# Dense path, attention layer: order of the Vector engine's preparation around the neighbour-maximum step, with some line-length tidying

A Trainium2 kernel in raw Bass, reviewed for correctness before it was run.

## The reference

~~~python
import numpy as np
import jax
import jax.numpy as jnp
def _softmax(x, axis=-1):
    return jax.nn.softmax(x, axis=axis)
def _gelu(x):
    return jax.nn.gelu(x, approximate=True)
def _silu(x):
    return jax.nn.silu(x)
def _sigmoid(x):
    return jax.nn.sigmoid(x)
def _layernorm(x, axis=-1, eps=1e-05):
    m = jnp.mean(x, axis=axis, keepdims=True)
    v = jnp.var(x, axis=axis, keepdims=True)
    return (x - m) / jnp.sqrt(v + eps)
def _scatter_add(tgt, idx, src, axis=0):
    return tgt.at[idx].add(src)
def _segment_sum(src, seg, n):
    return jax.ops.segment_sum(src, seg, n)
kernel_name = 'mk_gnn_resnorm_d4_gnn_r32_c984d5'
def setup_inputs(seed: int=0):
    np.random.seed(seed)
    _w = jnp.asarray
    def _rec_inputs():
        import jax
        import jax.numpy as jnp
        _gk = jax.random.key(seed)
        x = -0.0009044 + 1 * jax.random.normal(jax.random.fold_in(_gk, 1), (3125, 32), jnp.float32)
        src = jax.random.randint(jax.random.fold_in(_gk, 2), (100000,), 0, 3125, jnp.int32)
        dst = jax.random.randint(jax.random.fold_in(_gk, 3), (100000,), 0, 3125, jnp.int32)
        _o = jnp.argsort(dst, stable=True)
        src = src[_o]
        dst = dst[_o]
        edge_type_86 = jax.random.randint(jax.random.fold_in(_gk, 13), (100000,), 0, 86, jnp.int32)
        return (x, src, dst, edge_type_86)
    x, src, dst, edge_type_86 = _rec_inputs()
    def _L0_gnn_setup():
        import jax, jax.numpy as jnp
        import numpy as np
        N_NODES = 50000
        N_EDGES = 25000
        INP_DIM = 32
        OUT_DIM = 32
        ATTN_DIM = 32
        NUM_RELS = 86
        NUM_BASES = 16
        GAMMA = 0.0
        key = jax.random.key(seed)
        ks = jax.random.split(key, 12)
        return {'h': jax.random.normal(ks[0], (N_NODES, INP_DIM), jnp.float32), 'weight': jax.random.normal(ks[1], (NUM_BASES, INP_DIM, OUT_DIM), jnp.float32), 'w_comp': jax.random.normal(ks[2], (NUM_RELS, NUM_BASES), jnp.float32), 'self_loop_weight': jax.random.normal(ks[3], (INP_DIM, OUT_DIM), jnp.float32), 'A1_w': jax.random.normal(ks[4], (ATTN_DIM, INP_DIM), jnp.float32), 'A1_b': jax.random.normal(ks[5], (ATTN_DIM,), jnp.float32), 'A2_w': jax.random.normal(ks[6], (ATTN_DIM, INP_DIM), jnp.float32), 'A2_b': jax.random.normal(ks[7], (ATTN_DIM,), jnp.float32), 'rel_emb': jax.random.normal(ks[8], (NUM_RELS, ATTN_DIM), jnp.float32), 'src': jax.random.randint(ks[9], (N_EDGES,), 0, N_NODES, jnp.int32), 'dst': jax.random.randint(ks[10], (N_EDGES,), 0, N_NODES, jnp.int32), 'etype': jax.random.randint(ks[11], (N_EDGES,), 0, NUM_RELS, jnp.int32)}
    _L0_gnn_all = _L0_gnn_setup()
    _L0_gnn_in = {k: v for k, v in _L0_gnn_all.items() if k in ('weight', 'w_comp', 'self_loop_weight', 'A1_w', 'A1_b', 'A2_w', 'A2_b', 'rel_emb')}
    del _L0_gnn_all
    def _L1_gnn_setup():
        import jax, jax.numpy as jnp
        import numpy as np
        N_NODES = 50000
        N_EDGES = 50000
        D_FEAT = 32
        key = jax.random.key(seed)
        kx, ke = jax.random.split(key)
        x = jax.random.normal(kx, (N_NODES, D_FEAT), dtype=jnp.float32)
        edge_index = jax.random.randint(ke, (2, N_EDGES), 0, N_NODES, dtype=jnp.int64)
        return {'x': x, 'edge_index': edge_index, 'num_nodes': N_NODES}
    _L1_gnn_all = _L1_gnn_setup()
    _L1_gnn_in = {k: v for k, v in _L1_gnn_all.items() if k in ()}
    del _L1_gnn_all
    def _L2_gnn_setup():
        import jax, jax.numpy as jnp
        import numpy as np
        N_NODES = 3125
        N_EDGES = 50000
        DIM1 = 32
        LEAKY_SLOPE = 0.01
        key = jax.random.key(seed)
        k1, k2, k3, k4 = jax.random.split(key, 4)
        h = jax.random.normal(k1, (N_NODES, DIM1), dtype=jnp.float32)
        attn_w = jax.random.normal(k2, (2 * DIM1,), dtype=jnp.float32) * (1.0 / np.sqrt(2 * DIM1))
        src = jax.random.randint(k3, (N_EDGES,), 0, N_NODES, dtype=jnp.int32)
        dst = jax.random.randint(k4, (N_EDGES,), 0, N_NODES, dtype=jnp.int32)
        return {'h': h, 'attn_w': attn_w, 'src': src, 'dst': dst}
    _L2_gnn_all = _L2_gnn_setup()
    _L2_gnn_in = {k: v for k, v in _L2_gnn_all.items() if k in ('attn_w',)}
    del _L2_gnn_all
    def _L3_gnn_setup():
        import jax, jax.numpy as jnp
        import numpy as np
        N_NODES = 3125
        N_EDGES = 50000
        D_FEAT = 32
        K = 10
        ALPHA = 0.1
        key = jax.random.key(seed)
        k1, k2, k3 = jax.random.split(key, 3)
        feat = jax.random.normal(k1, (N_NODES, D_FEAT), dtype=jnp.float32)
        src = jax.random.randint(k2, (N_EDGES,), 0, N_NODES, dtype=jnp.int64)
        dst = jax.random.randint(k3, (N_EDGES,), 0, N_NODES, dtype=jnp.int64)
        return {'feat': feat, 'src': src, 'dst': dst}
    _L3_gnn_all = _L3_gnn_setup()
    _L3_gnn_in = {k: v for k, v in _L3_gnn_all.items() if k in ()}
    del _L3_gnn_all
    return {'x': x, 'src': src, 'dst': dst, 'edge_type_86': edge_type_86, 'L0_gnn_weight': _L0_gnn_in['weight'], 'L0_gnn_w_comp': _L0_gnn_in['w_comp'], 'L0_gnn_self_loop_weight': _L0_gnn_in['self_loop_weight'], 'L0_gnn_A1_w': _L0_gnn_in['A1_w'], 'L0_gnn_A1_b': _L0_gnn_in['A1_b'], 'L0_gnn_A2_w': _L0_gnn_in['A2_w'], 'L0_gnn_A2_b': _L0_gnn_in['A2_b'], 'L0_gnn_rel_emb': _L0_gnn_in['rel_emb'], 'L2_gnn_attn_w': _L2_gnn_in['attn_w']}
def reference(x, src, dst, edge_type_86, L0_gnn_weight, L0_gnn_w_comp, L0_gnn_self_loop_weight, L0_gnn_A1_w, L0_gnn_A1_b, L0_gnn_A2_w, L0_gnn_A2_b, L0_gnn_rel_emb, L2_gnn_attn_w):
    import jax
    import jax.numpy as jnp
    def _L0_gnn_ref(h, weight, w_comp, self_loop_weight, A1_w, A1_b, A2_w, A2_b, rel_emb, src, dst, etype):
        import jax, jax.numpy as jnp
        import numpy as np
        N_NODES = 50000
        N_EDGES = 25000
        INP_DIM = 32
        OUT_DIM = 32
        ATTN_DIM = 32
        NUM_RELS = 86
        NUM_BASES = 16
        GAMMA = 0.0
        E = src.shape[0]
        N = h.shape[0]
        x = h[src]
        y = h[dst]
        c = w_comp[etype]
        xb = jnp.einsum('ei,bio->ebo', x, weight)
        msg = jnp.einsum('eb,ebo->eo', c, xb)
        x_hat = x @ A1_w.T + A1_b
        y_hat = y @ A2_w.T + A2_b + rel_emb[etype]
        scale = jnp.sqrt(jnp.asarray(INP_DIM, h.dtype))
        a = jnp.tanh(jax.nn.relu(jnp.sum(x_hat * y_hat, axis=-1) / scale))
        a = jnp.where(a > GAMMA, a, jnp.zeros_like(a))
        nei = jax.ops.segment_sum(a[:, None] * msg, dst, num_segments=N)
        last_e = jax.ops.segment_max(jnp.arange(E, dtype=jnp.int32), dst, num_segments=N)
        last_e = jnp.clip(last_e, 0, E - 1)
        curr = h[src[last_e]] @ self_loop_weight
        in_deg = jax.ops.segment_sum(jnp.ones((E,), h.dtype), dst, num_segments=N)
        h_new = jnp.where((in_deg > 0)[:, None], nei + curr, jnp.zeros_like(nei))
        return jax.nn.relu(h_new)
    def _L1_gnn_ref(x, edge_index, num_nodes):
        import jax, jax.numpy as jnp
        import numpy as np
        N_NODES = 50000
        N_EDGES = 50000
        D_FEAT = 32
        src = edge_index[0]
        dst = edge_index[1]
        msgs = x[src]
        out = jax.ops.segment_sum(msgs, dst, num_segments=num_nodes)
        return out
    def _L2_gnn_ref(h, attn_w, src, dst):
        import jax, jax.numpy as jnp
        import numpy as np
        N_NODES = 3125
        N_EDGES = 50000
        DIM1 = 32
        LEAKY_SLOPE = 0.01
        N, d = h.shape
        s_src = h @ attn_w[:d]
        s_dst = h @ attn_w[d:]
        e = s_src[src] + s_dst[dst]
        e = jnp.where(e >= 0, e, LEAKY_SLOPE * e)
        m = jax.ops.segment_max(e, dst, num_segments=N)
        ex = jnp.exp(e - m[dst])
        denom = jax.ops.segment_sum(ex, dst, num_segments=N)
        alpha = ex / denom[dst]
        out = jax.ops.segment_sum(h[src] * alpha[:, None], dst, num_segments=N)
        return out
    def _L3_gnn_ref(feat, src, dst):
        import jax, jax.numpy as jnp
        import numpy as np
        N_NODES = 3125
        N_EDGES = 50000
        D_FEAT = 32
        K = 10
        ALPHA = 0.1
        n = feat.shape[0]
        ones = jnp.ones(src.shape[0], dtype=feat.dtype)
        out_deg = jax.ops.segment_sum(ones, src, num_segments=n)
        in_deg = jax.ops.segment_sum(ones, dst, num_segments=n)
        src_norm = jnp.clip(out_deg, 1.0, None) ** (-0.5)
        dst_norm = jnp.clip(in_deg, 1.0, None) ** (-0.5)
        feat0 = feat
        def step(f, _):
            f = f * src_norm[:, None]
            agg = jax.ops.segment_sum(f[src], dst, num_segments=n)
            f = agg * dst_norm[:, None]
            f = (1.0 - ALPHA) * f + ALPHA * feat0
            return (f, None)
        feat, _ = jax.lax.scan(step, feat, None, length=K)
        return feat
    edge_index = jnp.stack([src, dst])
    x = _layernorm(x + _L0_gnn_ref(x, L0_gnn_weight, L0_gnn_w_comp, L0_gnn_self_loop_weight, L0_gnn_A1_w, L0_gnn_A1_b, L0_gnn_A2_w, L0_gnn_A2_b, L0_gnn_rel_emb, src, dst, edge_type_86), axis=-1)
    x = _layernorm(x + _L1_gnn_ref(x, edge_index, 3125), axis=-1)
    x = _layernorm(x + _L2_gnn_ref(x, L2_gnn_attn_w, src, dst), axis=-1)
    x = _layernorm(x + _L3_gnn_ref(x, src, dst), axis=-1)
    return x
_drawn_inputs = setup_inputs
def setup_inputs(seed=0):
    import zlib
    import numpy as np
    out = dict(_drawn_inputs(seed))
    spreads = {}
    factors = {}
    for name, (base, spread) in spreads.items():
        noise = np.random.default_rng([zlib.crc32(name.encode()), seed]).standard_normal(out[name].shape)
        drawn = base * np.exp(spread * noise) if base else spread * noise
        out[name] = jnp.asarray(drawn.astype(out[name].dtype))
    for name, factor in factors.items():
        out[name] = (out[name] * factor).astype(out[name].dtype)
    return out
~~~

## The kernel before

This version passed the check below.

Parts that the change does not touch are left out, as marked.

~~~python
from contextlib import ExitStack
from math import sqrt
import concourse.bass as bass
from concourse import mybir
F32, I32 = mybir.dt.float32, mybir.dt.int32
BF16, F16, FP8, U8 = mybir.dt.bfloat16, mybir.dt.float16, mybir.dt.float8e4, mybir.dt.uint8
ALU, ACT, AX = mybir.AluOpType, mybir.ActivationFunctionType, mybir.AxisListType
P = 128
NODES, FEAT = 3125, 32
BLOCKS = -(-NODES // P)
NODES_PAD = BLOCKS * P
EDGES = 100000
TILES = -(-EDGES // P)
RELS, BASES = 86, 16
ROW = 64
BANK = 512
CHUNKS = [(c, min(BANK, NODES - c)) for c in range(0, NODES, BANK)]
PER_BANK = BANK // ROW
STEPS, ALPHA = 10, 0.1
SLOPE, EPS = 0.01, 1e-5
FAR = 1e30
REL_ROW = FEAT + FEAT * FEAT
EDGE_COLS = 4
GROUP = 16
GROUPS = -(-NODES // GROUP)
SLOTS = 5
WINDOW = SLOTS * P
PART = 7
UNROLL = 2 * PART
TURNS = GROUPS // UNROLL
AHEAD = 2
SPAN = PART * GROUP
COLS = GROUPS * GROUP
WINDOWS = GROUPS + PART
RUN = 20
ROWS_CHECKED = 125
PER_ROW = EDGES // ROWS_CHECKED
RUNS = PER_ROW // RUN
EDGES_PAD = -(-(EDGES + WINDOW) // P) * P
NOWHERE = NODES_PAD - 1
assert NOWHERE >= (GROUPS + AHEAD) * GROUP
ROWS_BY_SCALAR = 3
PAIRS = BLOCKS * GROUP
assert TURNS * UNROLL == GROUPS and PAIRS <= BANK and WINDOW % RUN == 0
MIXES = BASES + 1
REL_COLS = FEAT + BASES
MIXES_AT_ONCE = 4
MIX_STEPS = -(-MIXES // MIXES_AT_ONCE)
DST_AT = 96
SIDE = DST_AT + GROUP
ADJ_MAX = 16
P_REL, P_SUM, P_MAX, P_SOFT, P_OUTDEG, P_PROP = range(6)
ROWS_GATHERED = {P_REL: 3, P_SUM: 1, P_MAX: 2, P_SOFT: 2, P_OUTDEG: 0, P_PROP: 1}
SUM_COLS = {P_REL: FEAT, P_SUM: FEAT + 1, P_SOFT: FEAT + 1, P_OUTDEG: 1, P_PROP: FEAT}
# ... lines 55 to 88 left out
def gnn(nc, x_pad, edges, weight, w_comp, w_comp_t, self_loop, a1_t, a2_t, rel_emb, attn_w, out):
    ctx = ExitStack()
    with ctx:
        def sb(name, shape, dt=F32):
            return ctx.enter_context(nc.sbuf_tensor(name, shape, dt))
        def sem(name):
            return ctx.enter_context(nc.semaphore(name))
        feat_table = nc.dram_tensor("feat_table", [NODES_PAD, ROW], F32, kind="Internal").ap()
        dst_table = nc.dram_tensor("dst_table", [NODES_PAD, FEAT], F32, kind="Internal").ap()
        dst_parts = nc.dram_tensor("dst_parts", [NODES_PAD + P, 3 * FEAT], BF16, kind="Internal").ap()
        rel_table = nc.dram_tensor("rel_table", [RELS, REL_ROW], F32, kind="Internal").ap()
# ... lines 100 to 102 left out
        dst_rows = sb("dst_rows", [P, BLOCKS, FEAT])
        agg = sb("agg", [P, BLOCKS, FEAT + 1])
        work = sb("work", [P, BLOCKS, FEAT])
        stat = sb("stat", [P, 4, BLOCKS])
        src_norm = sb("src_norm", [P, BLOCKS])
        dst_norm = sb("dst_norm", [P, BLOCKS])
        aggT_parts = sb("aggT", [FEAT + 1, SPAN + COLS])
        aggT = aggT_parts[:, SPAN:SPAN + COLS]
        a12 = sb("a12", [FEAT + 1, 2 * FEAT])
        wc = sb("wc", [BASES, RELS])
# ... lines 113 to 128 left out
        ADJ_WORDS = -(-BLOCKS * COLS // 4)
# ... lines 130 to 143 left out
        ARENA = 21650
# ... lines 145 to 173 left out
        squares = sweep.cut(2 * PAIRS, BF16).rearrange("p (h v) -> p h v", h=2)
        turn_fp8 = sweep.cut(2 * BLOCKS * SPAN, FP8)
        turn_adj = turn_fp8.rearrange("p (h b n) -> p h b n", h=2, b=BLOCKS)
        turn_bytes = turn_fp8.bitcast(U8).rearrange("p (h b n) -> p h b n", h=2, b=BLOCKS)
        square_sums = sweep.cut(GROUPS + 1)
        COUNTS, TURNED, FETCHED, MIXED, MOVED = [bank * BANK for bank in (0, 2, 4, 5, 7)]
# ... lines 180 to 185 left out
        src_count = dense.cut(BLOCKS)
        s_src, s_src_small, s_dst, s_max, level = [dense.cut(BLOCKS) for _ in range(5)]
        spread_of = dense.cut(4)
        keep_at = dense.at
# ... lines 190 to 193 left out
        top = dense.cut(NODES)
        dense.at = shared_at
        PIECES = [(0, 2 * BANK), (2 * BANK, 2 * BANK), (4 * BANK, NODES - 4 * BANK)]
        EXP_BUFFERS = 4
        exps = dense.cut(EXP_BUFFERS * 2 * PIECES[-1][1]).rearrange("p (s e c) -> p s e c", s=EXP_BUFFERS, e=2)
        def exp_pieces():
            for n in range(BLOCKS * len(PIECES)):
                yield (n, n % EXP_BUFFERS, n // len(PIECES)) + PIECES[n % len(PIECES)]
        ps = ctx.enter_context(nc.psum_tensor("ps", [P, 8 * BANK], F32))
        def ps_block(b, cols, n=P, first_bank=0):
            at = first_bank * BANK + b * ROW
            return ps[0:n, at:at + cols]
        def ps_blocks(cols, b0, b1, n=P):
            return ps[0:n, b0 * ROW:b1 * ROW].rearrange("p (b c) -> p b c", c=ROW)[:, :, 0:cols]
        RUNS_AT = 7 * BANK
        inputs_loaded = sem("inputs_loaded")
        constants_made = sem("constants_made")
        cleared = sem("cleared")
        side_loaded = sem("side_loaded")
        vector_steps = sem("vector_steps")
        xT_out, xT_ready = sem("xT_out"), sem("xT_ready")
        projected = sem("projected")
        parts_split, parts_stored = sem("parts_split"), sem("parts_stored")
        dst_rows_made = sem("dst_rows_made")
        rows_made, rows_stored = sem("rows_made"), sem("rows_stored")
        runs_counted, runs_summed = sem("runs_counted"), sem("runs_summed")
        flag_ready = sem("flag_ready")
        window_in = [sem(f"window_in_{u}") for u in range(UNROLL)]
        gathered = [sem(f"gathered_{u}") for u in range(UNROLL)]
        side_in = [sem(f"side_in_{h}") for h in range(2)]
        side_hot_ready, side_hotT_out, side_hotT_copied = sem("side_hot_ready"), sem("side_hotT_out"), sem("side_hotT_copied")
        decoded = sem("decoded")
        row_distances, row_hot_ready = sem("row_distances"), sem("row_hot_ready")
        pairs_ready, pairs_used, adj_copied = sem("pairs_ready"), sem("pairs_used"), sem("adj_copied")
        per_edge_out, per_edge_copied = sem("per_edge_out"), sem("per_edge_copied")
        score_ready, weight_ready = sem("score_ready"), sem("weight_ready")
        mixed_ready, mixed_used, sumsT_copied = sem("mixed_ready"), sem("mixed_used"), sem("sumsT_copied")
        moved_out, moved_copied, adj_moved = sem("moved_out"), sem("moved_copied"), sem("adj_moved")
        sync_turns, tensor_turns = sem("sync_turns"), sem("tensor_turns")
        sweep_steps, scalar_turns = sem("sweep_steps"), sem("scalar_turns")
        flags_counted, flags_summed = sem("flags_counted"), sem("flags_summed")
        dense_steps = sem("dense_steps")
        layer_sums, layer_nodes, layer_copied = sem("layer_sums"), sem("layer_nodes"), sem("layer_copied")
        d_root_in, d_root_out = sem("d_root_in"), sem("d_root_out")
        parts_ready, chunk_out, chunk_copied = sem("parts_ready"), sem("chunk_out"), sem("chunk_copied")
        fold_out, fold_taken = sem("fold_out"), sem("fold_taken")
        degree_out = sem("degree_out")
        range_in, range_out = sem("range_in"), sem("range_out")
        d_top_ready, d_top_out = sem("d_top_ready"), sem("d_top_out")
        level_ready, diag1_ready, diag2_ready = sem("level_ready"), sem("diag1_ready"), sem("diag2_ready")
        row1_out, row2_out, row1_copied, row2_copied = sem("row1_out"), sem("row2_out"), sem("row1_copied"), sem("row2_copied")
        larger_ready = sem("larger_ready")
        exps_ready, soft_ready, soft_used = sem("exps_ready"), sem("soft_ready"), sem("soft_used")
        general_steps = sem("general_steps")
        turns, vector_turns = sem("turns"), sem("vector_turns")
        general_made = sem("general_made")
        embedding_in = sem("embedding_in")
        relations_out = sem("relations_out")
        table_ready = [sem(f"table_ready_{p}") for p in range(6)]
        table_stored = sem("table_stored")
        edge_in = sem("edge_in")
        rows_in = [sem(f"rows_in_{p}") for p in range(6)]
        rows_in_cleared = sem("rows_in_cleared")
        score_out, weight_out = sem("score_out"), sem("weight_out")
        tile_ready = sem("tile_ready")
        tile_done = sem("tile_done")
        sums_out, sums_copied, nodes_out = sem("sums_out"), sem("sums_copied"), sem("nodes_out")
        top_ready, top_out, top_copied = sem("top_ready"), sem("top_out"), sem("top_copied")
        last_ready, last_in = sem("last_ready"), sem("last_in")
        lastT_out, lastT_ready, current_out = sem("lastT_out"), sem("lastT_ready"), sem("current_out")
        root_in, root_out = sem("root_in"), sem("root_out")
        result_ready, stored = sem("result_ready"), sem("stored")
        LOADS = 16
        CONSTANTS = 8
        serial = {p: p * TILES for p in range(6)}
        summed = [p for p in range(6) if p != P_MAX]
        nth_sum = {p: n + 1 for n, p in enumerate(summed)}
        TABLES = {P_REL: 2, P_SUM: 3, P_MAX: 5, P_SOFT: 6, P_OUTDEG: 6, P_PROP: 7}
        def either(eng, if_sorted, if_counted, otherwise):
            eng.wait_ge(flag_ready, 1)
            with eng.If(eng.value_load(flags[0:1, 0:1], min_val=0, max_val=1) == 0):
# ... lines 275 to 282 left out
        def _(sp):
# ... lines 284 to 303 left out
            def run_sweep():
                sp.wait_ge(parts_stored, 32)
                def load_part(first, h, turn):
                    for n in range(PART):
                        at = sp.value_load(window_at[0:1, bass.ds(first + n, 1)], min_val=0, max_val=EDGES)
                        if turn is not None:
                            sp.wait_ge(score_ready, turn * UNROLL + (h * PART + n + 1))
                            sp.sem_inc(sync_turns, 1)
                        sp.dma_start(window[:, h * PART + n].rearrange("p k c -> p (k c)"),
                                     edges[bass.ds(at, WINDOW), :].rearrange("(p k) c -> p (k c)", p=P))\
                          .then_inc(window_in[h * PART + n], 16)
                    if turn is not None:
# ... lines 316 to 319 left out
                    for n in range(PART):
                        sp.dma_start(side[DST_AT:SIDE, h * PART + n, :, 0:FEAT],
                                     dst_parts[bass.ds((first + n) * GROUP, GROUP), :]
                                     .rearrange("d (j f) -> d j f", j=3)).then_inc(side_in[h], 16)
                load_part(0, 0, None)
# ... lines 325 to 331 left out
            def run_general():
# ... lines 333 to 335 left out
                def load_tiles(base):
                    with sp.Fori(0, TILES) as t:
                        sp.wait_ge(tile_done, t + (base + 1))
                        sp.dma_start(edge[:], edges[bass.ds(t * P, P), :]).then_inc(edge_in, 16)
                for p in range(P_PROP):
                    sp.wait_ge(table_ready[p], 1)
# ... lines 342 to 357 left out
        def _(pool):
            def numbers(to, pattern, base, step):
                pool.iota(to, pattern=pattern, base=base, channel_multiplier=step,
                          allow_small_or_imprecise_dtypes=True).then_inc(constants_made, 1)
            numbers(first_dst[:], [[GROUP, WINDOWS]], 0, 0)
# ... lines 363 to 368 left out
            for m in (ident, ident_bf):
                pool.affine_select(out=m[:], in_=m[:], compare_op=ALU.not_equal, fill=1.0, base=0,
                                   pattern=[[-1, P]], channel_multiplier=1).then_inc(constants_made, 1)
            def gather(to, table, index, done):
                pool.indirect_dma_start(to, None, table, bass.IndirectOffsetOnAxis(ap=index, axis=0)).then_inc(done, 16)
            def hold():
                pool.sem_inc(turns, 1)
# ... lines 376 to 385 left out
            def run_dense():
                pool.wait_ge(range_in, 1)
                pool.partition_all_reduce(spread_of[:, 1:2], spread_of[:, 0:1], P, bass.bass_isa.ReduceOp.max)\
                    .then_inc(range_out, 1)
            def run_general():
# ... lines 391 to 424 left out
        def _(pe):
# ... lines 426 to 441 left out
            def run_sweep():
                for s, n in ((pairs_used, 2), (mixed_used, UNROLL), (per_edge_out, UNROLL), (moved_out, 1)):
                    pe.sem_inc(s, n)
                def transpose_side(i, u):
                    pe.wait_ge(side_hot_ready, i * UNROLL + (u + 1))
                    pe.wait_ge(side_hotT_copied, i * UNROLL + (u + 1))
                    for k in range(SLOTS):
                        mm = nc.tensor.matmul(ps[0:SIDE, TURNED + k * P:TURNED + (k + 1) * P],
                                              side_hot[:, u % UNROLL, k, :], ident_bf[:], start=True, stop=True)
                    mm.then_inc(side_hotT_out, 1)
                def fetch_per_edge(i, u):
                    pe.wait_ge(side_hotT_copied, i * UNROLL + (u + 2))
                    s, turn = u % UNROLL, i + u // UNROLL
                    if s % PART == 0:
# ... lines 456 to 509 left out
            def run_dense():
# ... lines 511 to 517 left out
                def fold_chunk(c, before, parity):
# ... lines 519 to 527 left out
                    mm.then_inc(fold_out, 1)
                def neighbour_sum(before, half):
                    early = 5 * 4
                    order = [(0, 0, early), (1, 0, early), (0, early, BLOCKS), (1, early, BLOCKS)]
# ... lines 532 to 557 left out
                for at, w in CHUNKS:
                    pe.wait_ge(diag1_ready, -(-(at + w) // P))
                    nc.tensor.matmul(ps[:, at:at + w], ones[:], diag1[:, at:at + w], start=True, stop=True)\
                      .then_inc(row1_out, 1)
                for c, (at, w) in enumerate(CHUNKS):
                    pe.wait_ge(row1_copied, c + 1)
                    pe.wait_ge(diag2_ready, -(-(at + w) // P))
                    nc.tensor.matmul(ps[:, at:at + w], ones[:], diag2[:, at:at + w], start=True, stop=True)\
                      .then_inc(row2_out, 1)
                pe.wait_ge(row2_copied, len(CHUNKS))
                for nth, buf, b, at, w in exp_pieces():
                    pe.wait_ge(soft_ready, nth + 1)
                    for c in range(0, w, BANK):
                        cw = min(BANK, w - c)
                        mm = nc.tensor.matmul(ps[0:FEAT + 1, at + c:at + c + cw], agg[:, b, :],
                                              exps[:, buf, 1, c:c + cw], start=(b == 0), stop=(b == BLOCKS - 1))
                    mm.then_inc(soft_used, 1)
# ... lines 575 to 637 left out
        def _(act):
            a = nc.scalar
            act.wait_ge(inputs_loaded, 16 * LOADS)
            a.copy(rows[:, :, 0:FEAT], x[:])
            for nth, c in enumerate(range(0, NODES_PAD, BANK)):
                w = min(BANK, NODES_PAD - c)
                act.wait_ge(xT_out, nth + 1)
                a.copy(xT[0:FEAT, c:c + w], ps[0:FEAT, c:c + w]).then_inc(xT_ready, 1)
            for nth, b in enumerate(range(0, BLOCKS, PER_BANK)):
                e = min(b + PER_BANK, BLOCKS)
                act.wait_ge(projected, nth + 1)
                last_rows = a.copy(rows[:, b:e, FEAT:ROW], ps_blocks(FEAT, b, e))
                last_dst = a.copy(dst_rows[:, b:e, :], ps_blocks(ROW, b, e)[:, :, FEAT:ROW])
            last_rows.then_inc(rows_made, 1)
            last_dst.then_inc(dst_rows_made, 1)
            def run_sweep():
                for s, n in ((side_hotT_copied, 1), (adj_copied, 2), (per_edge_copied, 1), (sumsT_copied, 2),
                             (moved_copied, 1), (adj_moved, 2), (row_hot_ready, 1)):
                    act.sem_inc(s, n)
# ... lines 657 to 668 left out
                def copy_side(i, u):
                    act.wait_ge(side_hotT_out, i * UNROLL + (u + 1))
                    act.wait_ge(per_edge_out, i * UNROLL + (u + UNROLL - 1))
                    a.copy(side_hotT[:, u % 2, :], ps[0:SIDE, TURNED:TURNED + WINDOW]).then_inc(side_hotT_copied, 1)
                def copy_per_edge(i, u):
                    act.wait_ge(per_edge_out, i * UNROLL + (u + UNROLL + 1))
                    act.wait_ge(mixed_ready, i * UNROLL + max(u, 1))
                    a.copy(per_edge[:, u % 2].rearrange("p k c -> p (k c)"),
                           ps[:, FETCHED:FETCHED + SLOTS * REL_COLS]).then_inc(per_edge_copied, 1)
                def copy_adj(i, u):
                    s, turn = u % UNROLL, i + u // UNROLL
                    if s % PART == 0:
                        act.wait_ge(adj_moved, turn * 2 + (s // PART + 1))
                    act.wait_ge(pairs_used, i * UNROLL + (u + 3))
                    act.wait_ge(adj_copied, i * UNROLL + (u + 1))
                    act.sem_inc(scalar_turns, 1)
                    at = COUNTS + u % 2 * BANK
                    a.activation(squares[:, u % 2, :], ps[:, at:at + PAIRS], ACT.Square,
                                 accum_out=square_sums[:, bass.ds(i * UNROLL + u, 1)])
                    d0 = s % PART * GROUP
                    a.activation(turn_adj[:, s // PART, :, d0:d0 + GROUP],
                                 ps[:, at:at + PAIRS].rearrange("p (b d) -> p b d", d=GROUP), ACT.Copy,
                                 saturate=False).then_inc(adj_copied, 1)
                def copy_sums(i, u):
                    act.wait_ge(mixed_used, i * UNROLL + (u + UNROLL + 1))
                    if u % PART == 0:
                        act.wait_ge(moved_out, i * 2 + (u // PART + 1))
                    at = MIXED + u % 2 * BANK
                    a.copy(sumsT[:, u * GROUP:(u + 1) * GROUP, :].rearrange("p d m -> p (d m)"),
                           ps[:, at:at + GROUP * MIXES]).then_inc(sumsT_copied, 1)
                def move_adj(i, h):
                    act.wait_ge(adj_copied, i * UNROLL + (h * PART + PART + 2))
                    act.sem_inc(scalar_turns, 1)
                    a.activation(adj_bytes[:, :, bass.ds(i * (2 * SPAN) + h * SPAN, SPAN)], turn_bytes[:, h],
                                 ACT.Copy).then_inc(adj_moved, 1)
                def move_sums(i, h):
                    act.wait_ge(moved_out, i * 2 + (h + 3))
                    act.sem_inc(scalar_turns, 1)
                    a.copy(aggT_parts[0:FEAT, bass.ds(i * (2 * SPAN) + (h + 1) * SPAN, SPAN)], ps[0:FEAT, MOVED:MOVED + SPAN])\
                     .then_inc(moved_copied, 1)
                make_rows(0, 0)
                copy_side(0, 0)
                make_rows(0, 1)
                copy_side(0, 1)
                copy_per_edge(0, 0)
                copy_adj(0, 0)
                with act.Fori(0, TURNS) as i:
                    for u in range(UNROLL):
                        act.wait_ge(score_ready, i * UNROLL + (UNROLL + u + 1))
                        a.activation(weight_e[:, u, :], score[:, u, :], ACT.Tanh, scale=1.0 / sqrt(FEAT))\
                         .then_inc(weight_ready, 1)
                        copy_per_edge(i, u + 1)
                        copy_side(i, u + 2)
                        make_rows(i, u + 2)
                        if u % PART == PART - 1:
                            move_adj(i, u // PART)
                        copy_adj(i, u + 1)
                        copy_sums(i, u)
                        if u % PART == MIX_STEPS + 1:
                            move_sums(i, u // PART - 1)
                move_sums(TURNS, -1)
            def run_dense():
                def root(nth):
                    act.wait_ge(d_root_in, nth)
                    a.activation(stat[:, 2, :], stat[:, 1, :], ACT.Sqrt, bias=eps[:], scale=1.0 / FEAT)\
                     .then_inc(d_root_out, 1)
                def copy_chunks(before, first=False, half=0):
                    for c, (at, w) in enumerate(CHUNKS):
                        act.wait_ge(chunk_out, before + (c + 1))
                        if not (first and c < 2):
                            act.wait_ge(fold_out, before + (c - 1))
                        a.copy(chunkT[:, (c + half * len(CHUNKS)) % 2, 0:w],
                               ps[0:3 * FEAT + 1, c % 4 * BANK:c % 4 * BANK + w]).then_inc(chunk_copied, 1)
                root(1)
# ... lines 743 to 752 left out
                for c, (at, w) in enumerate(CHUNKS):
                    act.wait_ge(row1_out, c + 1)
                    a.copy(row1[:, at:at + w], ps[:, at:at + w]).then_inc(row1_copied, 1)
                act.wait_ge(row2_copied, len(CHUNKS))
                for nth, buf, b, at, w in exp_pieces():
                    if nth >= EXP_BUFFERS:
                        act.wait_ge(soft_used, nth - EXP_BUFFERS + 1)
                    a.activation(exps[:, buf, 0, 0:w], row1[:, at:at + w], ACT.Exp, bias=s_src[:, b:b + 1])
                    a.activation(exps[:, buf, 1, 0:w], row2[:, at:at + w], ACT.Exp, bias=s_src_small[:, b:b + 1])\
                     .then_inc(exps_ready, 1)
                root(3)
# ... lines 764 to 766 left out
                with act.Fori(0, STEPS // 2) as s:
                    copy_chunks(s * (2 * len(CHUNKS)) + len(CHUNKS), half=0)
                    copy_chunks(s * (2 * len(CHUNKS)) + 2 * len(CHUNKS), half=1)
                root(5)
            def run_general():
# ... lines 772 to 793 left out
        def _(dve):
# ... lines 795 to 805 left out
            def norm_end(link):
                link(v.reciprocal(stat[:, 3, :], stat[:, 2, :]))
                link(v.tensor_tensor(x[:], x[:], spread(stat[:, 3, :], FEAT), ALU.mult))
            def split(link, whole, rest, to):
                link(v.tensor_copy(to[0], whole))
                link(v.tensor_tensor(rest, whole, to[0], ALU.subtract))
                link(v.tensor_copy(to[1], rest))
                link(v.tensor_tensor(to[2], rest, to[1], ALU.subtract))
            v.memset(rel_side[:], 0.0).then_inc(cleared, 1)
            for tile, value in ((agg, 0.0), (eps, EPS), (stat, 0.0), (ones, 1.0), (flag_parts, 0.0)):
                link(v.memset(tile[:], value))
            link(v.memset(xT[FEAT:FEAT + 1, :], 1.0))
# ... lines 818 to 850 left out
            def run_sweep():
# ... lines 852 to 856 left out
                link(v.memset(square_sums, 0.0))
                link(v.memset(sumsT[:, SPAN:2 * SPAN, :], 0.0))
                dve.sem_inc(score_ready, UNROLL)
                dve.sem_inc(mixed_ready, 1)
                def decode(i, h):
# ... lines 862 to 869 left out
                    step(v.tensor_tensor(coeff[:, own, :, BASES], dst, after, ALU.not_equal))
                    step(v.tensor_tensor(off, dst, first_dst[:, bass.ds(i * UNROLL + h * PART, PART)].unsqueeze(2)
                                         .to_broadcast([P, PART, SLOTS]), ALU.subtract))
                    chain.wait()
# ... lines 874 to 889 left out
                def make_side(i, u):
                    s = u % UNROLL
                    n = [P, SLOTS, DST_AT]
                    v.tensor_tensor(side_hot[:, s, :, 0:DST_AT], row_no[:, 0:DST_AT].unsqueeze(1).to_broadcast(n),
                                    rel_f[:, s, :].unsqueeze(2).to_broadcast(n), ALU.is_equal)\
                     .then_inc(side_hot_ready, 1)
                def make_pairs(i, u):
                    s, h = u % UNROLL, u % 2
# ... lines 898 to 919 left out
                DECODE_STEPS = 12
# ... lines 921 to 947 left out
            def run_dense():
# ... lines 949 to 955 left out
                def to_agg(cols, nth):
                    dve.wait_ge(layer_nodes, nth)
                    for b in range(0, BLOCKS - 1, PER_BANK):
                        link(v.tensor_copy(agg[:, b:b + PER_BANK, 0:cols], ps_blocks(cols, b, b + PER_BANK)))
                    n = rows_of(BLOCKS - 1)
                    link(v.tensor_copy(agg[0:n, BLOCKS - 1:BLOCKS, 0:cols], ps_blocks(cols, BLOCKS - 1, BLOCKS, n)))
                def chunk_blocks(c):
                    b0 = CHUNKS[c][0] // P
                    return b0, min(b0 + 4, BLOCKS), P if c + 1 < len(CHUNKS) else rows_of(BLOCKS - 1)
                def folded(c, parity, cols):
                    b0, b1, n = chunk_blocks(c)
                    at = (4 + parity) * BANK
                    return ps[0:n, at:at + (b1 - b0) * ROW].rearrange("p (b c) -> p b c", c=ROW)[:, :, 0:cols]
                def split_nodes(half, b0, b1, n, whole, rest):
                    split(link, whole, rest, [parts[0:n, half, b0:b1, j * FEAT:(j + 1) * FEAT] for j in range(3)])
                    dve.sem_inc(parts_ready, 1)
                dve.sem_inc(layer_copied, len(CHUNKS))
                link(v.memset(parts, 0.0))
                link(v.memset(parts[:, :, :, 3 * FEAT:3 * FEAT + 1], 1.0))
                link(v.memset(fold, 0.0))
                for q in range(0, 3 * FEAT, FEAT):
                    link(v.tensor_copy(fold[q:q + FEAT, 0:FEAT], ident[q:q + FEAT, q:q + FEAT]))
                link(v.memset(fold[3 * FEAT:3 * FEAT + 1, FEAT:FEAT + 1], 1.0))
                to_agg(FEAT, 1)
                link(v.tensor_scalar(work[:], agg[:, :, 0:FEAT], 0.0, None, ALU.max))
                link(v.tensor_tensor(x[:], x[:], work[:], ALU.add))
                layer_norm(1)
                for c in range(len(CHUNKS)):
                    b0, b1, _ = chunk_blocks(c)
                    split_nodes(1, b0, b1, P, x[:, b0:b1, :], work[:, b0:b1, :])
                for c in range(len(CHUNKS)):
                    b0, b1, n = chunk_blocks(c)
                    dve.wait_ge(fold_out, c + 1)
                    link(v.tensor_copy(agg[0:n, b0:b1, :], folded(c, (c + len(CHUNKS)) % 2, FEAT + 1)))
                    dve.sem_inc(fold_taken, 1)
                link(v.tensor_scalar(dst_norm[:], agg[:, :, FEAT], 1.0, None, ALU.max))
                link(v.tensor_tensor(x[:], x[:], agg[:, :, 0:FEAT], ALU.add))
                layer_norm(2)
                for half, to in ((0, s_src), (1, s_dst)):
                    w = attn[:, half * FEAT:(half + 1) * FEAT].unsqueeze(1).to_broadcast([P, BLOCKS, FEAT])
                    link(v.tensor_tensor(work[:], x[:], w, ALU.mult))
                    link(v.tensor_reduce(to, work[:], AX.X, ALU.add))
                link(v.tensor_reduce(spread_of[:, 0:1], s_src, AX.X, ALU.max, apply_absolute_value=True))
                dve.sem_inc(range_in, 1)
                link(v.tensor_scalar(s_src_small, s_src, SLOPE, None, ALU.mult))
                link(v.tensor_copy(agg[:, :, 0:FEAT], x[:]))
                link(v.memset(agg[:, :, FEAT:FEAT + 1], 1.0))
                dve.wait_ge(range_out, 1)
                link(v.tensor_scalar(spread_of[:, 2:3], spread_of[:, 1:2], 1e-30, 4.0, ALU.max, ALU.mult))
                link(v.reciprocal(spread_of[:, 3:4], spread_of[:, 2:3]))
                link(v.tensor_scalar(s_max, s_src, spread_of[:, 3:4], 0.75, ALU.mult, ALU.add))
                link(v.tensor_scalar(top, adj[:, 0, 0:NODES], s_max[:, 0:1], None, ALU.min))
                for b in range(1, BLOCKS):
                    link(v.scalar_tensor_tensor(out=top, in0=adj[:, b, 0:NODES], scalar=s_max[:, b:b + 1], in1=top,
                                                op0=ALU.min, op1=ALU.max))
                dve.sem_inc(d_top_ready, 1)
                for c in range(len(CHUNKS)):
                    b0, b1, n = chunk_blocks(c)
                    dve.wait_ge(d_top_out, c + 1)
                    link(v.tensor_reduce(s_max[0:n, b0:b1], ps[0:n, b0 * P:b1 * P].rearrange("p (b c) -> p b c", c=P),
                                         AX.X, ALU.max))
                link(v.tensor_scalar(s_max, s_max, -0.75, spread_of[:, 2:3], ALU.add, ALU.mult))
                link(v.tensor_tensor(s_max, s_max, s_dst, ALU.add))
                link(v.scalar_tensor_tensor(out=s_max, in0=s_max, scalar=SLOPE, in1=s_max, op0=ALU.mult, op1=ALU.max))
                link(v.tensor_tensor(level, s_dst, s_max, ALU.subtract))
                dve.sem_inc(level_ready, 1)
                link(v.scalar_tensor_tensor(out=s_dst, in0=s_dst, scalar=SLOPE, in1=s_max, op0=ALU.mult,
                                            op1=ALU.subtract))
                for b in range(BLOCKS):
                    v.tensor_scalar(diag2[:, b * P:(b + 1) * P], ident[:], s_dst[:, b:b + 1], None, ALU.mult)\
                     .then_inc(diag2_ready, 1)
                for c, (at, w) in enumerate(CHUNKS):
                    dve.wait_ge(row2_out, c + 1)
                    v.tensor_copy(row2[:, at:at + w], ps[:, at:at + w]).then_inc(row2_copied, 1)
                def mask(nth, buf, b, at, w):
                    dve.wait_ge(larger_ready, nth + 1)
                    v.scalar_tensor_tensor(out=exps[:, buf, 1, 0:w], in0=exps[:, buf, 0, 0:w], scalar=1.0,
                                           in1=adj[:, b, at:at + w], op0=ALU.min, op1=ALU.mult)\
                     .then_inc(soft_ready, 1)
                before = None
                for piece in exp_pieces():
                    nth, buf, b, at, w = piece
                    dve.wait_ge(exps_ready, nth + 1)
                    v.tensor_tensor(exps[:, buf, 0, 0:w], exps[:, buf, 0, 0:w], exps[:, buf, 1, 0:w], ALU.max)\
                     .then_inc(larger_ready, 1)
                    if before:
                        mask(*before)
# ... lines 1043 to 1047 left out
                to_agg(FEAT + 1, 2)
                link(v.tensor_scalar(stat[:, 0, :], agg[:, :, FEAT], 1e-30, None, ALU.max))
                link(v.reciprocal(stat[:, 1, :], stat[:, 0, :]))
                link(v.tensor_tensor(work[:], agg[:, :, 0:FEAT], spread(stat[:, 1, :], FEAT), ALU.mult))
                link(v.tensor_tensor(x[:], x[:], work[:], ALU.add))
                layer_norm(3)
# ... lines 1054 to 1063 left out
                for c in range(len(CHUNKS)):
                    b0, b1, _ = chunk_blocks(c)
                    split_nodes(0, b0, b1, P, work[:, b0:b1, :], fresh[:, 0, 0:b1 - b0, :])
                def propagate(before, half):
                    for c in range(len(CHUNKS)):
                        b0, b1, n = chunk_blocks(c)
                        per_node = [n, b1 - b0, FEAT]
                        new, scaled, rest = work[0:n, b0:b1, :], fresh[0:n, 0, 0:b1 - b0, :], fresh[0:n, 1, 0:b1 - b0, :]
                        dve.wait_ge(fold_out, before + (c + 1))
                        link(v.tensor_tensor(new, folded(c, (c + half * len(CHUNKS)) % 2, FEAT),
                                             dst_norm[0:n, b0:b1].unsqueeze(2).to_broadcast(per_node), ALU.mult))
                        dve.sem_inc(fold_taken, 1)
                        link(v.tensor_tensor(new, new, x0[0:n, b0:b1, :], ALU.add))
                        link(v.tensor_tensor(scaled, new, src_norm[0:n, b0:b1].unsqueeze(2).to_broadcast(per_node),
                                             ALU.mult))
                        split_nodes(1 - half, b0, b1, n, scaled, rest)
                with dve.Fori(0, STEPS // 2) as s:
                    chain.enter(s, STEPS // 2, 2 * 7 * len(CHUNKS))
# ... lines 1082 to 1087 left out
            def run_general():
# ... lines 1089 to 1095 left out
                def sums_to_nodes(p, nth):
# ... lines 1097 to 1102 left out
                    for b in range(0, BLOCKS, PER_BANK):
                        e = min(b + PER_BANK, BLOCKS - 1)
                        if e > b:
                            link(v.tensor_copy(agg[:, b:e, 0:cols], ps_blocks(cols, b, e)))
                    n = rows_of(BLOCKS - 1)
                    link(v.tensor_copy(agg[0:n, BLOCKS - 1:BLOCKS, 0:cols], ps_blocks(cols, BLOCKS - 1, BLOCKS, n)))
                def top_to_nodes(nth):
                    dve.sem_inc(top_ready, 1)
# ... lines 1111 to 1121 left out
                link(v.memset(stat[:], 0.0))
                link(v.memset(agg[:], 0.0))
                dve.wait_ge(general_made, 2)
                dve.wait_ge(embedding_in, 16)
# ... lines 1126 to 1251 left out
                PER_STEP = 3 * TILES + len(CHUNKS) + 4 + 3
# ... lines 1253 to 1273 left out
def kernel(**inputs):
# ... lines 1275 to 1300 left out
    aps = {k: nc.dram_tensor(k, a.shape, mybir.dt.from_np(a.dtype), kind="ExternalInput").ap()
           for k, a in arrays.items()}
    out = nc.dram_tensor("out", [NODES_PAD, FEAT], F32, kind="ExternalOutput").ap()
# ... lines 1304 to 1307 left out
~~~

## The change

The change shortens the Vector engine's path to the neighbour-maximum table `top`. Only the source scores and their spread are needed for it, so the destination scores, the scaled source scores and the node matrix in `agg` move behind `dve.sem_inc(d_top_ready, 1)`. There they can overlap the TensorE work on `top`. The per-half score code becomes the helper `own_scores`, and three overlong lines are split.

~~~diff
--- before.py
+++ after.py
@@ -220,9 +220,10 @@
         flag_ready = sem("flag_ready")
         window_in = [sem(f"window_in_{u}") for u in range(UNROLL)]
         gathered = [sem(f"gathered_{u}") for u in range(UNROLL)]
         side_in = [sem(f"side_in_{h}") for h in range(2)]
-        side_hot_ready, side_hotT_out, side_hotT_copied = sem("side_hot_ready"), sem("side_hotT_out"), sem("side_hotT_copied")
+        side_hot_ready, side_hotT_out = sem("side_hot_ready"), sem("side_hotT_out")
+        side_hotT_copied = sem("side_hotT_copied")
         decoded = sem("decoded")
         row_distances, row_hot_ready = sem("row_distances"), sem("row_hot_ready")
         pairs_ready, pairs_used, adj_copied = sem("pairs_ready"), sem("pairs_used"), sem("adj_copied")
         per_edge_out, per_edge_copied = sem("per_edge_out"), sem("per_edge_copied")
@@ -240,9 +241,10 @@
         degree_out = sem("degree_out")
         range_in, range_out = sem("range_in"), sem("range_out")
         d_top_ready, d_top_out = sem("d_top_ready"), sem("d_top_out")
         level_ready, diag1_ready, diag2_ready = sem("level_ready"), sem("diag1_ready"), sem("diag2_ready")
-        row1_out, row2_out, row1_copied, row2_copied = sem("row1_out"), sem("row2_out"), sem("row1_copied"), sem("row2_copied")
+        row1_out, row2_out = sem("row1_out"), sem("row2_out")
+        row1_copied, row2_copied = sem("row1_copied"), sem("row2_copied")
         larger_ready = sem("larger_ready")
         exps_ready, soft_ready, soft_used = sem("exps_ready"), sem("soft_ready"), sem("soft_used")
         general_steps = sem("general_steps")
         turns, vector_turns = sem("turns"), sem("vector_turns")
@@ -703,9 +705,10 @@
                                  ACT.Copy).then_inc(adj_moved, 1)
                 def move_sums(i, h):
                     act.wait_ge(moved_out, i * 2 + (h + 3))
                     act.sem_inc(scalar_turns, 1)
-                    a.copy(aggT_parts[0:FEAT, bass.ds(i * (2 * SPAN) + (h + 1) * SPAN, SPAN)], ps[0:FEAT, MOVED:MOVED + SPAN])\
+                    a.copy(aggT_parts[0:FEAT, bass.ds(i * (2 * SPAN) + (h + 1) * SPAN, SPAN)],
+                           ps[0:FEAT, MOVED:MOVED + SPAN])\
                      .then_inc(moved_copied, 1)
                 make_rows(0, 0)
                 copy_side(0, 0)
                 make_rows(0, 1)
@@ -990,17 +993,15 @@
                     dve.sem_inc(fold_taken, 1)
                 link(v.tensor_scalar(dst_norm[:], agg[:, :, FEAT], 1.0, None, ALU.max))
                 link(v.tensor_tensor(x[:], x[:], agg[:, :, 0:FEAT], ALU.add))
                 layer_norm(2)
-                for half, to in ((0, s_src), (1, s_dst)):
+                def own_scores(half, to):
                     w = attn[:, half * FEAT:(half + 1) * FEAT].unsqueeze(1).to_broadcast([P, BLOCKS, FEAT])
                     link(v.tensor_tensor(work[:], x[:], w, ALU.mult))
                     link(v.tensor_reduce(to, work[:], AX.X, ALU.add))
+                own_scores(0, s_src)
                 link(v.tensor_reduce(spread_of[:, 0:1], s_src, AX.X, ALU.max, apply_absolute_value=True))
                 dve.sem_inc(range_in, 1)
-                link(v.tensor_scalar(s_src_small, s_src, SLOPE, None, ALU.mult))
-                link(v.tensor_copy(agg[:, :, 0:FEAT], x[:]))
-                link(v.memset(agg[:, :, FEAT:FEAT + 1], 1.0))
                 dve.wait_ge(range_out, 1)
                 link(v.tensor_scalar(spread_of[:, 2:3], spread_of[:, 1:2], 1e-30, 4.0, ALU.max, ALU.mult))
                 link(v.reciprocal(spread_of[:, 3:4], spread_of[:, 2:3]))
                 link(v.tensor_scalar(s_max, s_src, spread_of[:, 3:4], 0.75, ALU.mult, ALU.add))
@@ -1008,8 +1009,12 @@
                 for b in range(1, BLOCKS):
                     link(v.scalar_tensor_tensor(out=top, in0=adj[:, b, 0:NODES], scalar=s_max[:, b:b + 1], in1=top,
                                                 op0=ALU.min, op1=ALU.max))
                 dve.sem_inc(d_top_ready, 1)
+                own_scores(1, s_dst)
+                link(v.tensor_scalar(s_src_small, s_src, SLOPE, None, ALU.mult))
+                link(v.tensor_copy(agg[:, :, 0:FEAT], x[:]))
+                link(v.memset(agg[:, :, FEAT:FEAT + 1], 1.0))
                 for c in range(len(CHUNKS)):
                     b0, b1, n = chunk_blocks(c)
                     dve.wait_ge(d_top_out, c + 1)
                     link(v.tensor_reduce(s_max[0:n, b0:b1], ps[0:n, b0 * P:b1 * P].rearrange("p (b c) -> p b c", c=P),
~~~

## The check

The check is the build for the chip, then a run in the instruction-level simulator with its race detector on. The run must end, and the outputs must be finite and agree with the reference within bounds. The ways it can end:

A. it passes
B. a data race: two accesses to the same memory (SBUF, PSUM or DRAM) that nothing orders, a PSUM bank conflict among them
C. a semaphore race: a wait that different increments can meet, or an increment or clear that is not ordered with a wait and can change what the wait sees
D. deadlock or hang: instructions wait on each other for ever, whether the build finds the cycle, the simulator stops, or the run times out
E. NaN or inf turns up in an output or on the way
F. wrong values: finite, but they differ from the reference by more than the check allows
G. a read of memory that was never written or still holds another tile's data, or an access out of bounds
H. the build refuses the kernel: no space, an operand or instruction that the hardware rules do not allow, or a check of the builder such as low-precision accumulation
I. the chip stops the program with an error

## The review, before the run

**Semaphore declarations and `move_sums`.** Each split line creates the same names in the same order, so the count and allocation order stay the same. `a.copy(aggT_parts[...], ps[...])` keeps both operands and its `.then_inc(moved_copied, 1)`; only a line break moves.

**Values needed before `d_top_ready`.** `top` depends on `adj`, `s_max` and `spread_of`. `s_max` at that point comes from `s_src` and `spread_of[:, 3:4]`. `own_scores(0, s_src)` runs before the `tensor_reduce` into `spread_of[:, 0:1]`, and `range_in` follows that. No part of this path reads `s_dst`, `s_src_small` or `agg`.

**Values needed later.**
- `s_dst` is first read by `link(v.tensor_tensor(s_max, s_max, s_dst, ALU.add))`, after the `d_top_out` loop. `own_scores(1, s_dst)` stands before that loop.
- `s_src_small` is read by ScalarE as the bias of the second `ACT.Exp`, after `act.wait_ge(row2_copied, len(CHUNKS))`. Those increments come from Vector copies later in the stream.
- `agg` is read by the softmax matmuls after `pe.wait_ge(soft_ready, nth + 1)`, later still.

**Vector to Vector order.** The Trainium skill's page on VectorE says that program order alone does not make a same-engine read after write safe. Every moved instruction is still inside `link(...)`. The helper's body is not shown. However, the passing version already follows linked producers with a bare `dve.sem_inc(range_in, 1)` and `dve.sem_inc(d_top_ready, 1)`, which needs `link` to wait for completion. The moved writes are therefore complete before the later linked steps, `diag2`, `row2` and `soft_ready`.

**Chain counts.** Before: 4 links in the half loop, 1 for the spread, then 3 for `s_src_small`, the copy and the memset, 8 in all. After: 2 + 1 before the range wait, and 2 + 3 after `d_top_ready`, again 8. The count at the later `chain.enter(s, STEPS // 2, 2 * 7 * len(CHUNKS))` is unchanged.

**Cross-engine counts.** `range_in`, `range_out` and `d_top_ready` still go up once each. `d_top_out` is still awaited as `c + 1` over 7 chunks. No wait moved ahead of the increment that feeds it. The pool needs only `range_in` and TensorE needs `d_top_ready`; neither depends on a moved instruction, so no cycle forms.

**Memory overlap in the new window.** The moved writes now run while TensorE handles `top`. `work`, `agg` and `x` are separate `sb` tensors. `s_src_small` and `s_dst` are cuts of `dense`, made before `top`. In the old order both were written before `top` and read after it with right results, so `top` cannot overlay them. The same argument covers `s_max` and `spread_of`. `x` is only read here.

**Other readers of the moved buffers.** `work` is Vector scratch. The old `agg` contents are last used by `dst_norm` and the residual add, both Vector steps before `layer_norm(2)`. The shown `exps` writes come only after `row2_copied`, so their reuse of shared arena space is not brought forward.

**PSUM.** The moved instructions touch only SBUF. The `folded(...)` reads before `layer_norm(2)` still precede `d_top_ready`. The reductions from `ps` still wait on `d_top_out`, and the row matmuls still follow `level_ready` through the diagonals. No new bank conflict appears.

**Shapes, numerics, initialisation.** `own_scores` uses the same `attn` slice, broadcast, product and fp32 reduction. `work` is overwritten in full before each reduction, and the second use follows the first reduction in the chain. `agg[:, :, 0:FEAT]` and column `FEAT` are both still filled. The lost outer names `half`, `to` and `w` matter to no shown code; `w` is rebound by the later chunk loops.

**Least trust.** The place is the five links after `dve.sem_inc(d_top_ready, 1)`: a hidden TensorE or ScalarE line could use `d_top_ready` as the guard for `agg` or `s_dst`. The shown consumers use `soft_ready`, `level_ready` and `row2_copied`, and computing a column maximum from `top` has no need of either buffer.

Chances: A 94%, B 2%, C 1%, D 1%, E 0.4%, F 1%, G 0.3%, H 0.2%, I 0.1%.

Forecast: A

## The result

The version passed the check.

## Which parts matter

Each of these was run through the same check:

- the change without its part at lines 224 to 224 (from `side_hot_ready, side_hotT_out, side_hotT_copied = sem("side_hot_ready"`) of the kernel before: passed the check
- the change without its part at lines 244 to 244 (from `row1_out, row2_out, row1_copied, row2_copied = sem("row1_out"), sem("r`) of the kernel before: passed the check
- the change without its part at lines 998 to 1002 (from `link(v.tensor_reduce(spread_of[:, 0:1], s_src, AX.X, ALU.max, apply_ab`) of the kernel before: gave wrong values ("output 0 (3125, 32): relative error 1.417e-01 (under 2e-2 is asked for); farthest at (759, 9): -1.6465283632278442 for -0.5772309899330139")

## Why

The first two parts left out only split semaphore declarations over two lines, and the change passes with or without either. The same `sem(...)` names are made in the same order. The line break in `move_sums` was not left out alone (not run), but its operands and `.then_inc(moved_copied, 1)` are unchanged.

**Source scores.** The old loop `for half, to in ((0, s_src), (1, s_dst))` computed both score vectors. It became a definition, which computes nothing until called. `own_scores(0, s_src)` now stands just before the reduction into `spread_of[:, 0:1]`.

The run without lines 998 to 1002 shows what this call carries. That part appears to hold the insertion of `own_scores(0, s_src)` and the removal of three lines: `s_src_small`, the `agg` copy and the memset. Without it, the three lines run in both places, which by itself repeats the same values. By that reading no shown line then computes `s_src`.

Yet `s_src` feeds the spread, `s_max`, `s_src_small` and the bias of the first `ACT.Exp`. The run gave finite wrong values, with relative error 1.417e-01. What the bytes of `s_src` held there is not shown. They may be earlier data in a shared arena, which would fit finite values instead of NaN.

**Destination scores.** `own_scores(1, s_dst)` runs after `dve.sem_inc(d_top_ready, 1)` and before `link(v.tensor_tensor(s_max, s_max, s_dst, ALU.add))`, the first shown reader. Placed after that add, it would have let the add read an uncomputed `s_dst` (not run).

**Bias and matmul operands.** In the shown lines ScalarE reads `s_src_small` only after `act.wait_ge(row2_copied, len(CHUNKS))`. TensorE reads `agg` in the softmax only after `pe.wait_ge(soft_ready, nth + 1)`. Both semaphores are raised by Vector instructions later than the moved writes, so each of these readers waits for a later point in that stream.

**Old contents of `agg`.** `dst_norm` and the residual add read the neighbour sums before `layer_norm(2)`. The copy of `x` into `agg` moved later, not earlier. Moved above those reads, it would have destroyed the sums (not run).

**The window beside `top`.** While TensorE works on `top`, Vector now writes `work`, `s_dst`, `s_src_small` and `agg`. The passing version wrote `s_dst` and `s_src_small` before `top` and read them after it. An overlap with `top` would already have damaged them. The moved instructions touch no PSUM, and each `ps` reduction still waits on `d_top_out`.

**Counts.** The stretch had 8 links (4 + 1 + 3) and still has 8 (2 + 1 + 2 + 3). `range_in`, `range_out` and `d_top_ready` keep one increment each. The left-out run had 9 links by this count (1 + 3 + 2 + 3) and reached the value comparison without being reported as a hang. So the count of 8 does not appear to be fixed elsewhere.

The body of `link` and the TensorE lines around `d_top_ready` are left out. That they order the accesses follows from the pass with the race detector on. The overlap itself, and any time gained, was not measured in any run shown.

## On a chip

The Trainium skill's VectorE page says a same-engine read after write without a semaphore can return stale data on trn2, so a chip run rests on `link` waiting for completion, and its body is left out. Whether the moved work really hides behind the TensorE step on a chip is shown by nothing here.

## The review in hindsight

The forecast of A was right. What decided it was pairing each moved result with its first shown reader or the wait before it: `s_dst` with the `s_max` add, `s_src_small` with `row2_copied`, `agg` with `soft_ready`. Each producer stayed ahead of its reader.

The sentence that `own_scores(0, s_src)` runs before the `tensor_reduce` into `spread_of[:, 0:1]` names the dependency that the left-out run most likely broke, with wrong values as the outcome.

The least trust went to the five links after `d_top_ready`. They hold, and the only failing run shown appears instead to concern the call before `range_in`. The review closed that place too, in one sentence. The argument that `top` cannot overlay the score buffers was sound, since the older passing order would have overwritten them. No real flaw stands out.

## What to carry to other kernels

When a loop that computes several results becomes a helper called at separate places, list each old iteration and find its call. Leaving out the part that appears to hold one such call gave finite wrong values, not NaN or a hang, and it was the comparison with the reference that exposed it. For each write moved later, find its first reader on every engine and check that the semaphore it waits on is raised after the write, in its new place, has completed; a bare `sem_inc` that merely follows the write in program order, with no wait or drain between, does not show that.
